# A change to a kernel

A Trainium2 kernel in raw Bass for eight cores. Each change is traced through the code before it is run; then its result is given, and at the end why.

## The inputs

The reference program's inputs, by name, type and shape, before any split over the cores:

~~~text
L0_attn_x: float32 [4, 1024, 256]
L0_attn_Wq: float32 [256, 256]
L0_attn_bq: float32 [256]
L0_attn_Wk: float32 [256, 256]
L0_attn_bk: float32 [256]
L0_attn_Wv: float32 [256, 256]
L0_attn_bv: float32 [256]
L0_attn_W1: float32 [256, 256]
L0_attn_b1: float32 [256]
L0_attn_W2: float32 [1024, 256]
L0_attn_b2: float32 [1024]
L0_attn_W3: float32 [256, 1024]
L0_attn_b3: float32 [256]
L0_ffn_Wq: float32 [256, 256]
L0_ffn_Wk: float32 [256, 256]
L0_ffn_Wv: float32 [256, 256]
L0_ffn_Wo: float32 [256, 256]
L0_ffn_g1: float32 [256]
L0_ffn_b1: float32 [256]
L0_ffn_g2: float32 [256]
L0_ffn_b2: float32 [256]
L0_ffn_Wg: float32 [256, 8]
L0_ffn_W1: float32 [8, 256, 128]
L0_ffn_W2: float32 [8, 128, 256]
~~~

## The kernel

This version passes the check below. Parts that the changes do not touch are left out, as marked.

~~~python
import math
from contextlib import ExitStack
import concourse.bass as bass
from concourse import mybir
ACT = mybir.ActivationFunctionType
ALU = mybir.AluOpType
AX = mybir.AxisListType
F32 = mybir.dt.float32
F32R = mybir.dt.float32r
BF16 = mybir.dt.bfloat16
U32 = mybir.dt.uint32
CORES = 8
P = 128
NB, S, D = 4, 1024, 256
HID = 1024
NH, DK = 16, 16
NE, EH = 8, 128
T = S // P
K = D // P
HALF = 512
C = S // HALF
TH = T // C
M2 = HID // P
LN_EPS = 1e-5
NORM_FLOOR = 1e-24
PARTS = 3
NPOS = 6
STACK = NPOS * DK
SHIFT_ROWS = 2
SLOTS = 4
VW = 32
QUARTER = HALF // 4
class LayerNorm:
    def __init__(self, sb, nc, name, mhalf, groups, once=None, twice=0):
# ... lines 35 to 39 left out
        self.spread = sb(f"{name}_spread", [P, tiles, 2 if twice else 1])
# ... lines 41 to 47 left out
    def moments(self, dve, g):
# ... lines 49 to 54 left out
        for u in self.columns[g]:
            scale, add = ((1.0, LN_EPS), (1.0 + LN_EPS, LN_EPS * LN_EPS))[u]
# ... lines 57 to 70 left out
def three_products(pe, out, w, m, first, last):
    pe.matmul(out, w[0], m[0], start=first, stop=False)
    pe.matmul(out, w[0], m[1], start=False, stop=False)
    return pe.matmul(out, w[1], m[0], start=False, stop=last)
def build(nc, a, out):
    with ExitStack() as ctx:
        def sb(name, shape, dt=F32):
            return ctx.enter_context(nc.sbuf_tensor(name, shape, dt))
        size = {F32: 4, F32R: 4, BF16: 2}
        def region(*layers):
            held, buffers = [], []
            for layer in layers:
                held.append(sum(math.prod(shape[1:]) * size[dt] for _, shape, dt in layer))
            for layer in layers[:-1]:
                with ExitStack() as layer_ctx:
                    buffers += [layer_ctx.enter_context(nc.sbuf_tensor(*buffer)) for buffer in layer]
            buffers += [sb(*buffer) for buffer in layers[-1]]
            if held[-1] < max(held):
                sb(f"{layers[-1][0][0]}_room", [P, (max(held) - held[-1]) // 4])
            return buffers
        def weight_pair(name, shape):
            hi = sb(f"{name}_hi", shape, F32R)
            lo, raw = region([(f"{name}_lo", shape, F32R)], [(f"{name}_raw", shape, F32)])
            return (hi, lo), raw
        def flat(buffer):
            return buffer[:, :, :].rearrange("p a b -> p (a b)")
        def semaphore(name):
            return nc.alloc_semaphore(name)
        ident = sb("ident", [P, P])
        mhalf = sb("minus_half", [P, 2 * T])
        (wqk, wqk_raw), (wv, wv_raw), (w1, w1_raw) = (weight_pair(n, [P, K, w])
                                                      for n, w in (("wqk", 2 * D), ("wv", D), ("w1", D)))
        uqk, uv, uo = wqk, wv, w1
        w2_hi, k_stack = region([("w2_hi", [P, K, HID], F32R)], [("k_stack", [P, SLOTS, S], BF16)])
        w2_lo, w2_raw, q_stack = region([("w2_lo", [P, K, HID], F32R)], [("w2_raw", [P, K, HID], F32)],
                                        [("q_stack", [P, SLOTS, HALF], BF16)])
        w3_hi, o_rows = region([("w3_hi", [P, M2, D], F32R)], [("o_rows", [P, TH, D], F32)])
        w3_lo, w3_raw, *aoT = region([("w3_lo", [P, M2, D], F32R)], [("w3_raw", [P, M2, D], F32)],
                                     [("aoT_hi", [P, K, HALF], F32R), ("aoT_lo", [P, K, HALF], F32R)])
# ... lines 110 to 113 left out
        y_rows = x_in[:, TH:T, :]
        tok = sb("tok", [P, T, D])
        qk, *u2 = region([("qk", [P, T, 2 * D], F32)], [(f"u2_{n}", [P, NE, D], F32R) for n in ("hi", "lo")])
        xn = qk[:, T // 2:T, :].rearrange("p t (u d) -> p (t u) d", u=2)
# ... lines 118 to 125 stand in the diff
                                     [("rows_v", [P, T, D], F32), ("q_parts", [P, K * PARTS, HALF], BF16)])
        *wide, probs = region([(f"wide_{n}", [P, M2, HALF], F32R) for n in ("hi", "lo")],
                              [("probs", [P, 2 * T, HALF], F32)])
        hidden = wide
        oT = [sb(f"oT_{n}", [P, K, HALF], F32R) for n in ("hi", "lo")]
        xfT = oT
        *h1T, rest32, vh, o_out = region([(f"h1T_{n}", [P, K, HALF], F32R) for n in ("hi", "lo")],
                                         [("rest32", [P, K, HALF], F32), ("vh", [P, 2, T, VW], F32),
                                          ("o_out", [P, 2, QUARTER], F32)])
        xf32 = rest32
        f32 = sb("f32", [P, 2, HALF])
        v32 = f32[:, :, :].rearrange("p n (u d) -> p n u d", u=2)
        bias_rows = sb("bias_rows", [P, TH, D])
        bqk_row, bv_row = flat(bias_rows)[:, 0:2 * D], bias_rows[:, 2:4, :]
# ... lines 140 to 144 left out
        neg_hi, neg_lo = (flat(squares)[0:TH, n * P:(n + 1) * P].bitcast(BF16)
# ... lines 146 to 150 left out
        inv_sum = sb("inv_sum", [P, 2, TH])
        banks = ctx.enter_context(nc.psum_tensor("banks", [P, 8, HALF], F32))
        X, Y = 0, 4
        maxima = sb("maxima", [P, 2, TH])
        wg = sb("wg", [P, K, NE])
        col = {n: sb(f"norm_{n}", [P, K]) for n in ("g1", "b1", "g2", "b2")}
        lane = sb("lane", [P, TH, NE])
        gate = sb("gate", [P, TH, NE])
# ... lines 159 to 162 left out
        gap_exp = sb("gap_exp", [P, TH])
        gap_sum = sb("gap_sum", [P, TH])
        share = sb("share", [P, TH, 2])
# ... lines 166 to 174 stand in the diff
                   "W3T": (*w3, w3_raw), "Uqk": (*uqk, wqk_raw), "Uv": (*uv, wv_raw), "U1": (*u1, u1_raw),
                   "U2": (*u2, u2_raw), "Uo": (*uo, w1_raw)}
        loaded = {n: semaphore(f"{n}_loaded") for n in weights}
        turn = {n: i for i, n in enumerate(weights)}
        hi_cut, first_cut, later_cut = (semaphore(f"weights_{n}") for n in ("hi_cut", "first_cut", "later_cut"))
        def load_weights(sp, n):
            sp.dma_start(weights[n][2][:, :, :], a[n].rearrange("(k p) n -> p k n", p=P))\
                .then_inc(loaded[n], 16)
        def cut_weights_hi(act, n):
            hi, lo, raw = weights[n]
            act.wait_ge(loaded[n], 16)
            act.activation(hi[:, :, :], raw[:, :, :], ACT.Copy).then_inc(hi_cut, 1)
        def cut_weights_lo(eng, n):
            hi, lo, raw = weights[n]
            eng.wait_ge(hi_cut, turn[n] + 1)
            eng.tensor_tensor(lo[:, :, :], raw[:, :, :], hi[:, :, :].bitcast(F32), ALU.subtract)\
                .then_inc(later_cut if turn[n] else first_cut, 1)
        def wait_weights(pe, n):
            if turn[n] == 0:
                pe.wait_ge(first_cut, 1)
            else:
                pe.wait_ge(later_cut, turn[n])
        ident_zeroed, ident_ready = semaphore("ident_zeroed"), semaphore("ident_ready")
# ... lines 198 to 208 left out
        xT_ready, xT_hi, xT_lo = (semaphore(f"xT_{n}") for n in ("ready", "hi", "lo"))
# ... lines 210 to 214 left out
        qkT_ready, qkT_hi, qkT_lo = (semaphore(f"qkT_{n}") for n in ("ready", "hi", "lo"))
        tile_ready, f32_done = semaphore("tile_ready"), semaphore("f32_done")
        hi_done, lo_done = semaphore("hi_done"), semaphore("lo_done")
        o_ready, den_inverted, o_done = semaphore("o_ready"), semaphore("den_inverted"), semaphore("o_done")
# ... lines 219 to 225 stand in the diff
        unit_ready = semaphore("unit_ready")
        av_ready, av_copied, vh_ready = semaphore("av_ready"), semaphore("av_copied"), semaphore("vh_ready")
        q_loaded = [semaphore(f"q_loaded{n}") for n in range(SLOTS)]
        k_loaded = [semaphore(f"k_loaded{n}") for n in range(SLOTS)]
        shift_loaded = [semaphore(f"shift_loaded{n}") for n in range(SLOTS)]
        max_ready, max_read = semaphore("max_ready"), semaphore("max_read")
        neg_hi_done = semaphore("neg_hi_done")
        st_ready, exp_done, pv_done = semaphore("st_ready"), semaphore("exp_done"), semaphore("pv_done")
        o_copied = semaphore("o_copied")
# ... lines 235 to 249 stand in the diff
        CUT_H2 = [2 * T + K, 2 * T + 2 * K + M2]
        CUT_A = 2 * (T + K + M2)
        def bank_of(n):
# ... lines 253 to 259 left out
        UNITS = ((1, 0, 0, 2), (1, 1, 0, 3), (0, 0, 0, 0), (0, 1, 0, 1), (1, 0, 1, 2), (1, 1, 1, 3))
        EARLY_UNITS = 4
        AV_BANK = (4, 5, 0, 1)
        unit_stored = [semaphore(f"unit_stored{n}") for n in range(len(UNITS))]
        def unit_parts(n):
# ... lines 265 to 271 stand in the diff
        def transposed_step(j):
            return TH + 1 if j == 0 else step_base(j - 1) + (2 if j - 1 < NH - 2 else 1)
        xb = a["x"].rearrange("(t p) d -> p t d", p=P)
# ... lines 275 to 277 left out
        def _(sp):
            def store_unit(n):
                which, m, c, _ = UNITS[n]
                own = unit_parts(n)
                sources = ((own, own[:, 0:2, :], own[:, 0:1, :]) if which else
                           (own[:, 0:1, :].to_broadcast([P, 3, HALF]), own[:, 1:2, :].to_broadcast([P, 2, HALF]),
                            own[:, 2:3, :]))
                sp.wait_ge(part3_done, n + 1)
                for first, many, src in zip((0, 3, 5), (3, 2, 1), sources):
                    sp.dma_start((q_dram, k_dram)[which][P * m:P * m + P, first:first + many,
                                                         HALF * c:HALF * c + HALF], src).then_inc(unit_stored[n], 16)
            def load_stack(stack, rows, sems, j):
                sp.dma_start(stack[0:STACK, j % SLOTS, :], rows[DK * j:DK * j + DK, :, :]
                             .rearrange("r a s -> (r a) s")).then_inc(sems[j % SLOTS], 16)
            def load_shift(j):
                sp.wait_ge(max_read, transposed_step(j))
                for row, src in ((STACK, neg_hi), (STACK + 1, neg_lo)):
                    sp.dma_start(q_stack[row:row + 1, j % SLOTS, :].rearrange("o (t p) -> o t p", p=P),
                                 src[:, j % 2, :]).then_inc(shift_loaded[j % SLOTS], 16)
            for g, two in enumerate(pairs):
                sp.dma_start(x_in[:, two.start:two.stop, :], xb[:, two.start:two.stop, :]).then_inc(x_loaded[g], 16)
            load_weights(sp, "WqkT")
            for dst, src in ((bqk_row[:, 0:D], a["bq"]), (bqk_row[:, D:2 * D], a["bk"]), (bv_row[:, 0, :], a["bv"]),
                             (bv_row[:, 1, :], a["bv"])):
                sp.dma_start(dst, src.to_broadcast([P, D])).then_inc(consts, 16)
            load_weights(sp, "WvT")
            sp.dma_start(b3_row[:, :], a["b3"].to_broadcast([P, D])).then_inc(consts, 16)
            for dst, src in ((b1_col, "b1"), (b2_col, "b2"), *((col[n], f"f{n}") for n in col)):
                sp.dma_start(dst[:, :], a[src]).then_inc(consts, 16)
            sp.dma_start(wg[:, :, :], a["Ug"].rearrange("(k p) n -> p k n", p=P)).then_inc(consts, 16)
            for n in ("W1T", "W2T", "W3T"):
                load_weights(sp, n)
            sp.wait_ge(v_ready, T // 2)
            for n in ("Uqk", "Uv", "U1"):
                load_weights(sp, n)
            sp.wait_ge(qkT_ready, 4 * K)
            load_weights(sp, "U2")
            sp.wait_ge(tile_ready, CUT_H1[1] + K)
            load_weights(sp, "Uo")
            for n in range(EARLY_UNITS):
                store_unit(n)
            sp.wait_ge(unit_stored[2], 3 * 16)
            sp.wait_ge(tile_ready, CUT_A)
            for j in range(SLOTS):
                load_stack(q_stack, q_dram, q_loaded, j)
            store_unit(4)
            for n in (0, 4):
                sp.wait_ge(unit_stored[n], 3 * 16)
            for j in range(SLOTS):
                load_stack(k_stack, k_dram, k_loaded, j)
                if j == 1:
                    store_unit(5)
            for n in (1, 3, 5):
# ... lines 331 to 336 stand in the diff
                    sp.wait_ge(st_ready, T * (j + 1))
                    load_stack(q_stack, q_dram, q_loaded, j + SLOTS)
                    load_stack(k_stack, k_dram, k_loaded, j + SLOTS)
            for t in range(TH):
                sp.wait_ge(out_done, t + 1)
                sp.dma_start(outb[:, t, :], y_rows[:, t, :]).then_inc(out_stored, 16)
            sp.wait_ge(out_stored, 16 * TH)
        @block.gpsimd
        def _(pool):
            pool.memset(mhalf[:, :], -0.5).then_inc(ident_zeroed, 1)
            pool.memset(ident[:, :], 0.0).then_inc(ident_zeroed, 1)
            pool.wait_ge(ident_zeroed, 2)
            pool.affine_select(out=ident[:, :], in_=ident[:, :], compare_op=ALU.not_equal, fill=1.0, base=0,
                               pattern=[[-1, P]], channel_multiplier=1).then_inc(ident_ready, 1)
# ... lines 351 to 355 left out
            pool.iota(lane[:, :, :], [[0, TH], [1, NE]], base=0, channel_multiplier=0,
                      allow_small_or_imprecise_dtypes=True).then_inc(prepared, 1)
# ... lines 358 to 363 left out
            for n in range(T // 4, T // 2):
                two = slice(2 * n, 2 * n + 2)
                pool.wait_ge(v_hi, n + 1)
                pool.tensor_tensor(v[1][:, two, 0:D], v32[:, n % 2, :, :], v[0][:, two, 0:D].bitcast(F32),
                                   ALU.subtract).then_inc(v_lo_rest, 1)
# ... lines 369 to 376 left out
            pool.memset(k_stack[STACK:STACK + SHIFT_ROWS, :, :], 1.0).then_inc(prepared, 1)
            pool.wait_ge(prepared, 2)
            pool.memset(vh[:, :, :, :], 1.0).then_inc(prepared, 1)
# ... lines 380 to 382 left out
            def third_part(n):
                own = unit_parts(n)
                pool.wait_ge(part2_done, n + 1)
                pool.tensor_tensor(own[:, 2, :], rest32[:, n % 2, :], own[:, 1, :], ALU.subtract)\
# ... lines 387 to 389 left out
            cut_weights_lo(pool, "Uo")
            def head_values(j):
                if j >= 2:
                    pool.wait_ge(pv_done, 4 * (j - 1))
# ... lines 394 to 416 stand in the diff
        def _(act):
            def cut_hi(n, hi):
                act.wait_ge(f32_done, n + 1)
                act.activation(hi, f32[:, n % 2, :], ACT.Copy).then_inc(hi_done, 1)
            def make(n, bank, func, **kw):
# ... lines 422 to 425 left out
                act.activation(f32[:, n % 2, :], banks[:, bank, :], func, **kw).then_inc(f32_done, 1)
            def x_transposed_hi():
                for n in range(2 * K):
                    c, k = divmod(n, K)
                    act.wait_ge(xT_ready, n + 1)
                    act.activation(xT[0][:, k, HALF * c:HALF * c + HALF], banks[:, X + n, :], ACT.Copy)\
                        .then_inc(xT_hi, 1)
            def values_hi(n):
                act.wait_ge(v_biased, n + 1)
                act.activation(v[0][:, 2 * n:2 * n + 2, 0:D], v32[:, n % 2, :, :], ACT.Copy).then_inc(v_hi, 1)
            def qk_transposed_hi(tiles):
                for n in tiles:
                    which, c, k = 1 - n // (C * K), n // K % 2, n % K
                    act.wait_ge(qkT_ready, n + 1)
                    act.activation((qT, kT)[which][0][:, k, HALF * c:HALF * c + HALF], banks[:, Y + n % 4, :],
                                   ACT.Copy).then_inc(qkT_hi, 1)
# ... lines 442 to 451 left out
            def o_transposed_hi(c):
                for k in range(K):
                    act.wait_ge(oT_ready, K * c + k + 1)
                    act.activation(oT[0][:, k, :], banks[:, Y + k, :], ACT.Copy).then_inc(oT_hi, 1)
# ... lines 456 to 507 left out
            def first_part(n):
                which, m, c, bank = UNITS[n]
                act.wait_ge(unit_ready, n + 1)
                act.activation(unit_parts(n)[:, 0, :], banks[:, bank, :], ACT.Copy,
                               scale=1.0 if which else DK ** -0.5).then_inc(part1_done, 1)
            def second_part(n):
                act.wait_ge(rest_done, n + 1)
                act.activation(unit_parts(n)[:, 1, :], rest32[:, n % 2, :], ACT.Copy).then_inc(part2_done, 1)
# ... lines 516 to 534 left out
            cut_weights_hi(act, "Uo")
# ... lines 536 to 541 left out
            def copy_o(j):
# ... lines 543 to 545 left out
                act.activation(o_out[:, j % 2, :], banks[:, PV + j % 2, 0:QUARTER], ACT.Copy).then_inc(o_copied, 1)
            def attention_hi(k):
                act.wait_ge(aoT_ready, k + 1)
                act.activation(aoT[0][:, k, :], banks[:, k, :], ACT.Copy).then_inc(aoT_hi, 1)
            for j in range(NH):
                for kt in range(T):
# ... lines 552 to 560 stand in the diff
                               scale=col["g2"][:, k:k + 1]).then_inc(xf_done, 1)
# ... lines 562 to 580 stand in the diff
                dve.wait_ge(hi_done, n + 1)
                dve.tensor_tensor(lo, f32[:, n % 2, :], hi.bitcast(F32), ALU.subtract).then_inc(lo_done, 1)
            def cut_many(first, tiles, dst):
                for m in tiles:
                    cut_lo(first + m, dst[0][:, m, :], dst[1][:, m, :])
            def attention_rows(c):
                for t in halves[c]:
                    bank = banks[:, (Y, X)[c] + t % 4, :]
                    dve.wait_ge(o_ready, t + 1)
                    dve.reciprocal(rden[:, t:t + 1], bank[:, D:D + 1]).then_inc(den_inverted, 1)
                    dve.wait_ge(den_inverted, t + 1)
                    dve.tensor_scalar(tok[:, t, :], bank[:, 0:D], rden[:, t:t + 1], None, ALU.mult)\
                        .then_inc(o_done, 1)
            def o_transposed_lo(c):
                for k in range(K):
                    dve.wait_ge(oT_hi, K * c + k + 1)
                    dve.tensor_tensor(oT[1][:, k, :], banks[:, Y + k, :], oT[0][:, k, :].bitcast(F32),
                                      ALU.subtract).then_inc(oT_lo, 1)
            def values_biased(n):
# ... lines 600 to 602 left out
                dve.tensor_tensor(v32[:, n % 2, :, :], banks[:, X + n, :].rearrange("p (u d) -> p u d", u=2),
                                  bv_row[:, :, :], ALU.add).then_inc(v_biased, 1)
            def values_lo(n):
                two = slice(2 * n, 2 * n + 2)
                dve.wait_ge(v_hi, n + 1)
                dve.tensor_tensor(v[1][:, two, 0:D], v32[:, n % 2, :, :], v[0][:, two, 0:D].bitcast(F32),
                                  ALU.subtract).then_inc(v_lo, 1)
# ... lines 610 to 614 left out
            def qk_transposed_lo(n):
# ... lines 616 to 619 left out
                dve.tensor_tensor(dst[1][:, k, half], banks[:, Y + n % 4, :], dst[0][:, k, half].bitcast(F32),
                                  ALU.subtract).then_inc(qkT_lo, 1)
# ... lines 622 to 628 left out
            def first_residual(g):
# ... lines 630 to 632 left out
                for t in pairs[g]:
                    dve.wait_ge(h3_normed, t + 1)
                    dve.tensor_tensor(tok[:, t, :], tok[:, t, :], x_in[:, t, :], ALU.add).then_inc(x1_done, 1)
# ... lines 636 to 647 left out
            def unit_rest(n):
                which, m, c, bank = UNITS[n]
# ... lines 650 to 652 left out
                dve.scalar_tensor_tensor(out=rest32[:, n % 2, :], in0=banks[:, bank, :],
                                         scalar=1.0 if which else DK ** -0.5, in1=unit_parts(n)[:, 0, :],
                                         op0=ALU.mult, op1=ALU.subtract).then_inc(rest_done, 1)
# ... lines 656 to 664 left out
            def x_transposed_lo(c):
                half = slice(HALF * c, HALF * c + HALF)
                for k in range(K):
                    dve.wait_ge(xT_hi, K * c + k + 1)
                    dve.tensor_tensor(xT[1][:, k, half], banks[:, X + K * c + k, :], xT[0][:, k, half].bitcast(F32),
                                      ALU.subtract).then_inc(xT_lo, 1)
# ... lines 671 to 682 left out
            for t in range(T):
                dve.wait_ge(qk_ready, t + 1)
                dve.tensor_tensor(qk[:, t, :], banks[:, Y + t % 4, :], bqk_row[:, :], ALU.add).then_inc(qk_biased, 1)
# ... lines 686 to 741 left out
            for t in range(TH):
                ln_z.normalise(dve, t, z[:, t, :], tok[:, t, :]).then_inc(z_done, 1)
# ... lines 744 to 747 left out
            def negated_maxima(j):
# ... lines 749 to 751 left out
                if j >= 2:
                    dve.wait_ge(shift_loaded[(j - 2) % SLOTS], 32 * ((j - 2) // SLOTS + 1))
                dve.tensor_scalar(neg_hi[:, j % 2, :], turned, -1.0, None, ALU.mult).then_inc(neg_hi_done, 1)
                dve.wait_ge(neg_hi_done, j + 1)
                dve.scalar_tensor_tensor(out=neg_lo[:, j % 2, :], in0=turned, scalar=-1.0, in1=neg_hi[:, j % 2, :],
                                         op0=ALU.mult, op1=ALU.subtract).then_inc(max_read, 1)
            def divide_head(j):
# ... lines 759 to 764 stand in the diff
                    .then_inc(o_divided, 1)
            def attention_lo(k):
# ... lines 767 to 772 stand in the diff
            for q in range(TH):
                tile_maximum(1, q, TH + 1 + q + 1)
            for j in range(NH):
                base, more = step_base(j), j + 2 < NH
                if more:
# ... lines 778 to 800 stand in the diff
                ln_m.wait_roots(dve, g)
                for t in some:
                    ln_m.normalise(dve, t, m_rows[:, t, :], z[:, t, :]).then_inc(m_normed, 1)
            for k in range(K):
                dve.wait_ge(xf_hi, k + 1)
                dve.tensor_tensor(xfT[1][:, k, :], xf32[:, k, :], xfT[0][:, k, :].bitcast(F32), ALU.subtract)\
                    .then_inc(xf_lo, 1)
            def after(step):
# ... lines 809 to 814 stand in the diff
            for t in range(TH):
                step(dve.max(top[:, t, :], gate[:, t, :]))
            after(5)
            step(dve.tensor_tensor(gap[:, :], top[:, :, 1], top[:, :, 0], ALU.subtract))
            for t in range(TH):
# ... lines 820 to 825 stand in the diff
            step(dve.reciprocal(share[:, :, 0], gap_sum[:, :]))
            after(13)
            step(dve.tensor_tensor(share[:, :, 1], gap_exp[:, :], share[:, :, 0], ALU.mult))
            for u in range(2):
                step(dve.tensor_tensor(picked[:, u, :, :], lane[:, :, :],
                                       top_lane[:, :, u:u + 1].to_broadcast([P, TH, NE]), ALU.is_equal))
            after(16)
            for u in range(2):
                step(dve.tensor_tensor(weighted[:, u, :, :], picked[:, u, :, :],
# ... lines 835 to 860 stand in the diff
                ln_o.wait_roots(dve, t)
                ln_o.normalise(dve, t, y_rows[:, t, :], y_rows[:, t, :]).then_inc(y_normed, 1)
                dve.wait_ge(y_normed, t + 1)
                dve.tensor_tensor(y_rows[:, t, :], y_rows[:, t, :], tok[:, t, :], ALU.add).then_inc(out_done, 1)
# ... lines 865 to 870 left out
        def _(pe):
            def values(n):
                for u in range(2):
                    t = 2 * n + u
                    wait_weights(pe, "WvT")
                    for k in range(K):
                        mm = three_products(pe, banks[:, X + n, D * u:D * u + D],
# ... lines 878 to 906 left out
            def attend(c):
                for t in halves[c]:
                    bank, q = banks[:, (Y, X)[c] + t % 4, 0:D + 2], t % TH
# ... lines 910 to 956 left out
            def mlp_out(c, tiles):
                wait_weights(pe, "W3T")
                for t in tiles:
                    bank, q = banks[:, (X, Y)[c] + t % 4, 0:D], t % TH
# ... lines 961 to 987 left out
            for t in range(T):
# ... lines 989 to 994 left out
                for k in range(K):
                    mm = three_products(pe, banks[:, Y + t % 4, :], [w[:, k, P * t:P * t + P] for w in xT],
# ... lines 997 to 1012 left out
            hidden_2(0)
            transpose_o(1)
            mlp_out(0, (0, 1))
# ... lines 1016 to 1022 stand in the diff
            def attention_input(c):
                for q in range(TH):
                    t = TH * c + q
                    if c == 1 and q >= 2:
                        fill(Y, FILL_ROWS[q - 2])
# ... lines 1028 to 1030 left out
                    for k in range(K):
                        mm = pe.transpose(banks[:, AX_BANK[c] + k, P * q:P * q + P], a_rows[:, t, P * k:P * k + P],
                                          ident[:, :])
                        if q == TH - 1:
                            mm.then_inc(tile_ready, 1)
            def project_unit(n):
                which, m, c, bank = UNITS[n]
# ... lines 1038 to 1071 left out
            def max_tile(j, q, step):
                slot = j % SLOTS
                if q == 0:
                    pe.wait_ge(q_loaded[slot], 16 * (j // SLOTS + 1))
                    pe.wait_ge(k_loaded[slot], 16 * (j // SLOTS + 1))
# ... lines 1077 to 1089 left out
            def transposed_scores(j, kt):
                n, slot, rows = T * j + kt, j % SLOTS, STACK + SHIFT_ROWS
                if kt == 0:
                    pe.wait_ge(shift_loaded[slot], 32 * (j // SLOTS + 1))
                if n >= 2:
                    pe.wait_ge(exp_done, n - 1)
                pe.matmul(banks[:, ST + n % 2, :], k_stack[0:rows, slot, P * kt:P * kt + P], q_stack[0:rows, slot, :],
                          start=True, stop=True).then_inc(st_ready, 1)
            def weigh_values(j, kt):
                pe.wait_ge(exp_done, T * j + kt + 1)
                if kt == 0:
                    pe.wait_ge(vh_ready, j + 1)
                    if j >= 2:
                        pe.wait_ge(o_divided, j - 1)
                for u in range(4):
                    mm = pe.matmul(banks[VW * u:VW * u + VW, PV + j % 2, 0:QUARTER], vh[:, j % 2, kt, :],
                                   probs[:, (T * j + kt) % (2 * T), QUARTER * u:QUARTER * u + QUARTER],
                                   start=kt == 0, stop=kt == T - 1)
                if kt % 2 == 1:
                    mm.then_inc(pv_done, 1)
            def transpose_head(j):
# ... lines 1111 to 1116 stand in the diff
                mm.then_inc(aoT_ready, 1)
            fill(PV + 1, FILL_LOADS)
            for q in range(TH):
                max_tile(0, q, q + 1)
                fill(PV + 1, FILL_MAXIMA)
            transpose_maxima(0, TH)
            for q in range(TH):
                max_tile(1, q, TH + 1 + q + 1)
                fill(PV + 1, FILL_MAXIMA)
            pe.wait_ge(prepared, 3)
            for j in range(NH):
                base, more = step_base(j), j + 2 < NH
                for kt in range(T):
                    transposed_scores(j, kt)
                    if more and kt == 0:
                        max_tile(j + 2, 0, base + 1)
                    if j + 1 < NH and kt == 1:
                        transpose_maxima(j + 1, base)
                    if more and kt >= 2 and kt % 2 == 0:
                        max_tile(j + 2, kt // 2, base + 2 + kt // 2)
                    if kt >= LAG and kt % 2 == 1:
                        weigh_values(j, kt - LAG)
                        weigh_values(j, kt - LAG + 1)
                    elif j > 0 and kt == 1:
                        weigh_values(j - 1, T - 2)
# ... lines 1142 to 1170 stand in the diff
                    mm = pe.matmul(banks[:, GATE_BANK, NE * t:NE * t + NE], xf32[:, k, P * t:P * t + P], wg[:, k, :],
# ... lines 1172 to 1225 stand in the diff
    f = {n.removeprefix("L0_ffn_"): np.asarray(v) for n, v in inputs.items() if n.startswith("L0_ffn_")}
    arrays = {"WqkT": np.concatenate([a["Wq"].T, a["Wk"].T], axis=1)}
    arrays |= {f"W{n}T": a[f"W{n}"].T for n in "v123"}
    arrays |= {n: a[n].reshape(1, -1) for n in ("bq", "bk", "bv", "b3")}
    arrays |= {n: a[n].reshape(-1, P).T for n in ("b1", "b2")}
    arrays |= {"Uqk": np.concatenate([f["Wq"], f["Wk"]], axis=1), "Uv": f["Wv"], "Uo": f["Wo"], "Ug": f["Wg"]}
# ... lines 1232 to 1234 left out
def kernel(**inputs):
# ... lines 1236 to 1240 left out
    shapes = {n: v.shape for n, v in shared.items()} | {"x": (S, D)}
    aps = {n: nc.dram_tensor(f"in_{n}", shape, F32, kind="ExternalInput").ap() for n, shape in shapes.items()}
    out = nc.dram_tensor("out", [HALF, D], F32, kind="ExternalOutput").ap()
    build(nc, aps, out)
    maps = []
    for core in range(CORES):
# ... lines 1247 to 1251 left out
~~~

## The check

Each version is built for the chip and then run in the instruction-level simulator with its race detector on. The run must end, and the outputs must be finite and agree with the reference within bounds. A version can fail by a data race, a semaphore race, a deadlock, NaN or inf, wrong values, a read of memory that it has not written, or a refusal by the build. The simulator fills memory that was never written with NaN and refuses most reads of bytes that still belong to an earlier tile.

## Change 1, to the kernel above

~~~diff
--- before.py
+++ after.py
@@ -118,8 +118,8 @@
         u2_raw = xn
         (xT, u1_raw) = weight_pair("xT", [P, K, S])
         u1 = xT
-        *qT, k_parts, lifted = region([(f"qT_{n}", [P, K, S], F32R) for n in ("hi", "lo")],
-                                      [("k_parts", [P, K * PARTS, S], BF16)], [("lifted", [P, NE, HALF], F32)])
+        *qT, k_parts, moe_part = region([(f"qT_{n}", [P, K, S], F32R) for n in ("hi", "lo")],
+                                      [("k_parts", [P, K * PARTS, S], BF16)], [("moe_part", [P, 2, 2, D], F32)])
         kT = [sb(f"kT_{n}", [P, K, S], F32R) for n in ("hi", "lo")]
         axT = kT
         *v, rows_v, q_parts = region([(f"v_{n}", [P, T, D + 2], F32R) for n in ("hi", "lo")],
@@ -166,9 +166,7 @@
         picked = sb("picked", [P, 2, TH, NE])
         weighted = sb("weighted", [P, 2, TH, NE])
         cw = sb("cw", [P, TH, NE])
-        cw_pair = sb("cw_pair", [P, TH, 2 * NE], F32R)
-        cwT = flat(uv[0])[0:2 * NE, 0:HALF]
-        spread32, spread = (flat(w)[0:2 * NE, :].rearrange("r (e p) -> r e p", e=NE) for w in (wqk_raw, uqk[1]))
+        wo_last = wqk_raw
         q_dram = nc.dram_tensor("q_rows", [D, NPOS, HALF], BF16).ap()
         k_dram = nc.dram_tensor("k_rows", [D, NPOS, S], BF16).ap()
         weights = {"WqkT": (*wqk, wqk_raw), "WvT": (*wv, wv_raw), "W1T": (*w1, w1_raw), "W2T": (*w2, w2_raw),
@@ -219,7 +217,9 @@
         oT_ready, oT_hi, oT_lo = (semaphore(f"oT_{n}") for n in ("ready", "hi", "lo"))
         h3_ready, h3_biased, h3_normed = semaphore("h3_ready"), semaphore("h3_biased"), semaphore("h3_normed")
         x1_done = semaphore("x1_done")
-        prepared, spread_set = semaphore("buffers_prepared"), semaphore("spread_set")
+        prepared, rows_zeroed = semaphore("buffers_prepared"), semaphore("last_rows_zeroed")
+        wo_last_loaded, last_ready = semaphore("wo_last_loaded"), semaphore("last_heads_ready")
+        wo_added, last_added = semaphore("wo_added"), semaphore("last_heads_added")
         a_normed, z_done = semaphore("a_normed"), semaphore("z_done")
         part1_done, rest_done = semaphore("part1_done"), semaphore("rest_done")
         part2_done, part3_done = semaphore("part2_done"), semaphore("part3_done")
@@ -235,15 +235,12 @@
         o_turned, inv_done, o_divided = semaphore("o_turned"), semaphore("inv_done"), semaphore("o_divided")
         aoT_ready = semaphore("aoT_ready")
         aoT_hi, aoT_lo = semaphore("aoT_hi"), semaphore("aoT_lo")
-        wo_ready, x2_done, m_normed = semaphore("wo_ready"), semaphore("x2_done"), semaphore("m_normed")
+        wo_ready, m_normed = semaphore("wo_ready"), semaphore("m_normed")
         xfT_ready, xf_done, xf_hi, xf_lo = (semaphore(f"xf_{n}") for n in ("ready", "done", "hi", "lo"))
         gate_ready, choose, gap_exp_done = semaphore("gate_ready"), semaphore("choose"), semaphore("gap_exp_done")
-        cw_hi, cw_lo = semaphore("cw_hi"), semaphore("cw_lo")
-        cwT_ready, cwT_copied, cw_spread = semaphore("cwT_ready"), semaphore("cwT_copied"), semaphore("cw_spread")
-        up_ready, up_lifted, up_weighed = semaphore("up_ready"), semaphore("up_lifted"), semaphore("up_weighed")
-        up_hi = semaphore("up_hi")
-        up_lo = [semaphore(f"up_lo{n}") for n in range(2)]
-        down_ready, y_done, y_normed = semaphore("down_ready"), semaphore("y_done"), semaphore("y_normed")
+        up_ready, up_hi, up_lo = semaphore("up_ready"), semaphore("up_hi"), semaphore("up_lo")
+        down_ready, y_summed, y_normed = semaphore("down_ready"), semaphore("y_summed"), semaphore("y_normed")
+        part_scaled, part_added = semaphore("part_scaled"), semaphore("part_added")
         out_done, out_stored = semaphore("out_done"), semaphore("out_stored")
         CUT_P = [0, T]
         CUT_H1 = [2 * T, 2 * T + K + M2]
@@ -265,7 +262,12 @@
             which, m, c, _ = UNITS[n]
             return (q_parts, k_parts)[which][:, PARTS * m:PARTS * m + PARTS, HALF * c:HALF * c + HALF]
         ST, PV, LAG = 4, 6, 3
-        WIDE_BANK, CW_BANK, GATE_BANK, CWT_BANK = 2, (0, 1, 6), 6, 7
+        DIRECT = 2
+        WO_BANK, LAST_BANK = 2, ((0, 1, 0, 1), (4, 5, 6, 3))
+        GATE_BANK, UP_BANK, DOWN_BANK, FINAL_BANK = 6, (7, 0, 1), (2, 4), (7, 0, 1, 4)
+        def last_out(n, t):
+            column = D * (t // 2) if n == 0 else 0
+            return banks[:, LAST_BANK[n][t], column:column + D]
         HEAD0 = 2 * TH + 1
         def step_base(j):
             return HEAD0 + (TH + 1) * j
@@ -331,6 +333,11 @@
                 sp.wait_ge(unit_stored[n], 3 * 16)
             load_shift(0)
             for j in range(NH):
+                if j == SLOTS:
+                    for u in range(TH):
+                        sp.dma_start(wo_last[VW * u:VW * u + DK, :, 0:D],
+                                     a["Uo"][D - DIRECT * DK:D, :].rearrange("(n r) d -> r n d", n=DIRECT))\
+                            .then_inc(wo_last_loaded, 16)
                 if j + 1 < NH:
                     load_shift(j + 1)
                 if j + SLOTS < NH:
@@ -394,23 +401,18 @@
                 pool.tensor_copy(vh[:, j % 2, :, 0:DK], rows_v[:, :, DK * j:DK * j + DK]).then_inc(vh_ready, 1)
             pool.wait_ge(av_copied, T // 2)
             pool.wait_ge(prepared, 3)
+            pool.memset(o_rows[:, :, D - DIRECT * DK:D], 0.0).then_inc(rows_zeroed, 1)
             for j in range(NH):
                 head_values(j)
-            pool.wait_ge(vh_ready, NH)
-            pool.memset(spread32[:, :, :], 0.0).then_inc(spread_set, 1)
-            for n in range(2):
-                pool.wait_ge(spread_set, n + 1)
-                pool.affine_select(out=spread32[:, :, :], in_=spread32[:, :, :], compare_op=ALU.not_equal, fill=1.0,
-                                   base=-NE * n, pattern=[[-1, NE], [0, P]], channel_multiplier=1)\
-                    .then_inc(spread_set, 1)
-            pool.wait_ge(spread_set, 3)
-            pool.tensor_copy(spread[:, :, :], spread32[:, :, :]).then_inc(spread_set, 1)
             for g in range(len(own_pairs)):
                 ln_m.roots(pool, g)
-            for e in range(0, NE, 2):
-                pool.wait_ge(up_hi, e + 1)
-                pool.tensor_tensor(hidden[1][:, e, :], lifted[:, e, :], hidden[0][:, e, :].bitcast(F32), ALU.subtract)\
-                    .then_inc(up_lo[0], 1)
+            late = slice(TH // 2, TH)
+            for e in range(NE - 1):
+                pool.wait_ge(part_scaled, 2 * (e + 1))
+                if e > 0:
+                    pool.wait_ge(part_added, e)
+                pool.tensor_tensor(y_rows[:, late, :], moe_part[:, e % 2, :, :], (y_rows if e else z)[:, late, :],
+                                   ALU.add).then_inc(part_added, 1)
             for t in range(TH):
                 ln_o.roots(pool, t)
         @block.scalar
@@ -552,9 +554,9 @@
                     exponential(j, kt)
                     if kt == LAG and j > 0:
                         copy_o(j - 1)
+                    if (j, kt) in ((NH - 2, 4), (NH - 1, 1)):
+                        attention_hi(j - (NH - 2))
             copy_o(NH - 1)
-            attention_hi(0)
-            attention_hi(1)
             for k in range(K):
                 act.wait_ge(xfT_ready, k + 1)
                 act.activation(xf32[:, k, :], banks[:, k, :], ACT.Identity, bias=col["b2"][:, k:k + 1],
@@ -562,19 +564,25 @@
             for k in range(K):
                 act.wait_ge(xf_done, k + 1)
                 act.activation(xfT[0][:, k, :], xf32[:, k, :], ACT.Copy).then_inc(xf_hi, 1)
-            def lift(e):
+            def expert_hi(e):
                 act.wait_ge(up_ready, e + 1)
-                act.activation(lifted[:, e, :], banks[:, WIDE_BANK + e % 4, :], ACT.Relu).then_inc(up_lifted, 1)
+                act.activation(hidden[0][:, e, :], banks[:, UP_BANK[e % 3], :], ACT.Relu).then_inc(up_hi, 1)
+            def expert_scaled(e):
+                act.wait_ge(down_ready, 2 * (e + 1))
+                if e >= 2:
+                    act.wait_ge(part_added, e - 1)
+                for u in range(2):
+                    act.activation(moe_part[:, e % 2, u, :], banks[:, DOWN_BANK[e % 2] + 1, D * u:D * u + D], ACT.Copy,
+                                   scale=cw[:, 2 + u, e:e + 1]).then_inc(part_scaled, 1)
             act.wait_ge(choose, 6)
             act.activation(gap_exp[:, :], gap[:, :], ACT.Exp).then_inc(gap_exp_done, 1)
+            for e in range(3):
+                expert_hi(e)
             act.wait_ge(choose, 19)
-            act.activation(cw_pair[:, :, 0:NE], cw[:, :, :], ACT.Copy).then_inc(cw_hi, 1)
-            for n in range(NE + 4):
-                if n < NE:
-                    lift(n)
-                if n >= 4:
-                    act.wait_ge(up_weighed, n - 3)
-                    act.activation(hidden[0][:, n - 4, :], lifted[:, n - 4, :], ACT.Copy).then_inc(up_hi, 1)
+            for e in range(NE - 1):
+                expert_scaled(e)
+                if e + 3 < NE:
+                    expert_hi(e + 3)
         @block.vector
         def _(dve):
             def cut_lo(n, hi, lo):
@@ -759,6 +767,8 @@
                 turned = banks[:, PV + j % 2, QUARTER:QUARTER + P].rearrange("p (u r) -> p u r", u=TH)
                 dve.wait_ge(o_turned, j + 1)
                 dve.reciprocal(inv_sum[:, j % 2, :], turned[:, :, DK]).then_inc(inv_done, 1)
+                if j >= NH - DIRECT:
+                    return
                 dve.wait_ge(inv_done, j + 1)
                 dve.tensor_tensor(o_rows[:, :, DK * j:DK * j + DK], turned[:, :, 0:DK],
                                   inv_sum[:, j % 2, :].unsqueeze(2).to_broadcast([P, TH, DK]), ALU.mult)\
@@ -767,6 +777,13 @@
                 dve.wait_ge(aoT_hi, k + 1)
                 dve.tensor_tensor(aoT[1][:, k, :], banks[:, k, :], aoT[0][:, k, :].bitcast(F32), ALU.subtract)\
                     .then_inc(aoT_lo, 1)
+            def add_wo(k, two):
+                rows = z[:, 2 * two:2 * two + 2, :]
+                dve.wait_ge(wo_ready, 2 * k + two + 1)
+                if k > 0:
+                    dve.wait_ge(wo_added, two + 1)
+                dve.tensor_tensor(rows, banks[:, WO_BANK + two, :].rearrange("p (t d) -> p t d", t=2), rows, ALU.add)\
+                    .then_inc(wo_added, 1)
             for q in range(TH):
                 tile_maximum(0, q, q + 1)
             negated_maxima(0)
@@ -778,23 +795,36 @@
                     tile_maximum(j + 2, 0, base + 1)
                 if j + 1 < NH:
                     negated_maxima(j + 1)
+                if j >= NH - 2:
+                    attention_lo(j - (NH - 2))
+                if j == NH - 1:
+                    add_wo(0, 1)
+                    add_wo(1, 0)
                 if more:
                     for q in range(1, TH - 1):
                         tile_maximum(j + 2, q, base + 2 + q)
                 if j > 0:
                     divide_head(j - 1)
+                if j == NH - 2:
+                    dve.wait_ge(z_done, TH)
+                    add_wo(0, 0)
                 if more:
                     tile_maximum(j + 2, TH - 1, base + 1 + TH)
-            attention_lo(0)
+            def last_head_row(n, t):
+                dve.wait_ge(inv_done, NH - DIRECT + n + 1)
+                dve.wait_ge(last_ready, TH * n + t + 1)
+                dve.wait_ge(*((wo_added, K + t // 2 + 1), (last_added, t + 1))[n])
+                dve.scalar_tensor_tensor(out=z[:, t, :], in0=last_out(n, t),
+                                         scalar=inv_sum[:, n, t:t + 1], in1=z[:, t, :], op0=ALU.mult, op1=ALU.add)\
+                    .then_inc(last_added, 1)
+            add_wo(1, 1)
+            for t in range(TH):
+                last_head_row(0, t)
             divide_head(NH - 1)
-            attention_lo(1)
-            dve.wait_ge(z_done, TH)
             for g, some in enumerate(own_pairs):
                 for t in some:
-                    dve.wait_ge(wo_ready, t + 1)
-                    dve.tensor_tensor(z[:, t, :], banks[:, WIDE_BANK + t, 0:D], z[:, t, :], ALU.add)\
-                        .then_inc(x2_done, 1)
-                    dve.wait_ge(x2_done, t + 1)
+                    last_head_row(1, t)
+                    dve.wait_ge(last_added, TH + t + 1)
                     ln_m.tile_stats(dve, t, z[:, t, :])
                 ln_m.moments(dve, g)
             for g, some in enumerate(own_pairs):
@@ -809,6 +839,11 @@
                 dve.wait_ge(choose, step)
             def step(instruction):
                 instruction.then_inc(choose, 1)
+            def expert_lo(e):
+                dve.wait_ge(up_hi, e + 1)
+                dve.scalar_tensor_tensor(out=hidden[1][:, e, :], in0=banks[:, UP_BANK[e % 3], :], scalar=0.0,
+                                         in1=hidden[0][:, e, :].bitcast(F32), op0=ALU.max, op1=ALU.subtract)\
+                    .then_inc(up_lo, 1)
             dve.wait_ge(gate_ready, 1)
             step(dve.tensor_copy(gate[:, :, :], banks[:, GATE_BANK, 0:TH * NE].rearrange("p (t e) -> p t e", e=NE)))
             after(1)
@@ -820,6 +855,7 @@
                 step(dve.max_index(top_at[:, t, :], top[:, t, :], gate[:, t, :]))
             after(10)
             step(dve.tensor_copy(top_lane[:, :, :], top_at[:, :, 0:2]))
+            expert_lo(0)
             dve.wait_ge(gap_exp_done, 1)
             step(dve.tensor_scalar(gap_sum[:, :], gap_exp[:, :], 1.0, None, ALU.add))
             after(12)
@@ -835,26 +871,26 @@
                                        share[:, :, u:u + 1].to_broadcast([P, TH, NE]), ALU.mult))
             after(18)
             step(dve.tensor_tensor(cw[:, :, :], weighted[:, 0, :, :], weighted[:, 1, :, :], ALU.add))
-            dve.wait_ge(cw_hi, 1)
-            dve.tensor_tensor(cw_pair[:, :, NE:2 * NE], cw[:, :, :], cw_pair[:, :, 0:NE].bitcast(F32), ALU.subtract)\
-                .then_inc(cw_lo, 1)
-            dve.wait_ge(cwT_ready, 1)
-            dve.tensor_copy(cwT[:, :], banks[0:2 * NE, CWT_BANK, :]).then_inc(cwT_copied, 1)
-            def hidden_lo(e):
-                dve.wait_ge(up_hi, e + 1)
-                dve.tensor_tensor(hidden[1][:, e, :], lifted[:, e, :], hidden[0][:, e, :].bitcast(F32), ALU.subtract)\
-                    .then_inc(up_lo[1], 1)
-            for e in range(NE):
-                dve.wait_ge(up_lifted, e + 1)
-                dve.wait_ge(cw_spread, e + 1)
-                dve.tensor_tensor(lifted[:, e, :], lifted[:, e, :], banks[:, CW_BANK[e % 3], :], ALU.mult).then_inc(up_weighed, 1)
-                if e >= 2 and e % 2 == 0:
-                    hidden_lo(e - 1)
-            hidden_lo(NE - 1)
+            after(19)
+            def expert_row(e, t, bank, column, ready):
+                dve.wait_ge(down_ready, ready)
+                if e > 0:
+                    dve.wait_ge(y_summed, 2 * (e - 1) + min(t, 1) + 1)
+                if t >= 2:
+                    dve.wait_ge(part_added, e)
+                dve.scalar_tensor_tensor(out=y_rows[:, t, :], in0=banks[:, bank, column:column + D],
+                                         scalar=cw[:, t, e:e + 1], in1=(y_rows if e else z)[:, t, :],
+                                         op0=ALU.mult, op1=ALU.add).then_inc(y_summed, 1)
+            expert_lo(1)
+            expert_lo(2)
+            for e in range(NE - 1):
+                for t in range(2):
+                    expert_row(e, t, DOWN_BANK[e % 2], D * t, 2 * e + 1)
+                if e + 3 < NE:
+                    expert_lo(e + 3)
             def output_moments(t):
-                dve.wait_ge(down_ready, t + 1)
-                dve.tensor_tensor(y_rows[:, t, :], banks[:, WIDE_BANK + t, 0:D], z[:, t, :], ALU.add).then_inc(y_done, 1)
-                dve.wait_ge(y_done, t + 1)
+                expert_row(NE - 1, t, FINAL_BANK[t], 0, 2 * (NE - 1) + t + 1)
+                dve.wait_ge(y_summed, 2 * (NE - 1) + t + 1)
                 ln_o.tile_stats(dve, t, y_rows[:, t, :])
                 ln_o.moments(dve, t)
             def output_rows(t):
@@ -1016,7 +1052,7 @@
             hidden_1(1)
             mlp_out(0, (2, 3))
             hidden_2(1)
-            FILL_ROWS, FILL_LOADS, FILL_MAXIMA = (8, 3), 38, 3
+            FILL_ROWS, FILL_LOADS, FILL_MAXIMA, FILL_TAIL = (8, 3), 38, 3, (14, 3, 5)
             def fill(bank, many):
                 for _ in range(many):
                     pe.matmul(banks[:, bank, :], uqk[0][:, 0, 0:P], uqk[0][:, 1, :], start=True, stop=True)
@@ -1111,6 +1147,22 @@
                 pe.wait_ge(o_copied, j + 1)
                 pe.transpose(banks[:, PV + j % 2, QUARTER:QUARTER + P], o_out[:, j % 2, :], ident[:, :])\
                     .then_inc(o_turned, 1)
+            def last_head(n):
+                pe.wait_ge(wo_last_loaded, 16 * TH)
+                for u in range(TH):
+                    if n == 0 and u >= 2:
+                        pe.wait_ge(last_ready, u - 1)
+                    pe.matmul(last_out(n, u), o_out[VW * u:VW * u + DK, n, :], wo_last[VW * u:VW * u + DK, n, 0:D],
+                              start=True, stop=True).then_inc(last_ready, 1)
+            def wo_rows(k, two):
+                pe.wait_ge(aoT_lo, k + 1)
+                if k > 0:
+                    pe.wait_ge(wo_added, two + 1)
+                for t in (2 * two, 2 * two + 1):
+                    mm = three_products(pe, banks[:, WO_BANK + two, D * (t % 2):D * (t % 2) + D],
+                                        [w[:, k, P * t:P * t + P] for w in aoT], [m[:, k, :] for m in uo],
+                                        True, True)
+                mm.then_inc(wo_ready, 1)
             def transpose_o_rows(k):
                 for u in range(TH):
                     mm = pe.transpose(banks[:, k, P * u:P * u + P], o_rows[:, u, P * k:P * k + P], ident[:, :])
@@ -1142,29 +1194,41 @@
                         weigh_values(j - 1, T - 1)
                     if kt == T - 3 and j > 0:
                         transpose_head(j - 1)
-                    if kt == T - 1 and j == NH - 1:
+                    if (j, kt) == (NH - 2, LAG):
                         pe.wait_ge(max_read, transposed_step(NH - 1))
-                        pe.wait_ge(o_divided, NH // K)
                         transpose_o_rows(0)
+                    if (j, kt) == (NH - 2, T - 1):
+                        wait_weights(pe, "Uo")
+                        wo_rows(0, 0)
+                    if (j, kt) == (NH - 1, 0):
+                        pe.wait_ge(rows_zeroed, 1)
+                        pe.wait_ge(o_divided, NH - DIRECT)
+                        transpose_o_rows(1)
+                    if (j, kt) == (NH - 1, 1):
+                        wo_rows(0, 1)
+                    if (j, kt) == (NH - 1, 4):
+                        wo_rows(1, 0)
+                    if (j, kt) == (NH - 1, 6):
+                        wo_rows(1, 1)
+                    if (j, kt) == (NH - 1, T - 1):
+                        last_head(0)
             for kt in range(T - 2, T):
                 weigh_values(NH - 1, kt)
             transpose_head(NH - 1)
-            pe.wait_ge(o_divided, NH)
-            transpose_o_rows(1)
-            wait_weights(pe, "Uo")
             pe.wait_ge(exp_done, NH * T)
-            pe.wait_ge(aoT_lo, K)
-            for t in range(TH):
-                for k in range(K):
-                    mm = three_products(pe, banks[:, WIDE_BANK + t, 0:D], [w[:, k, P * t:P * t + P] for w in aoT],
-                                        [m[:, k, :] for m in uo], k == 0, k == K - 1)
-                mm.then_inc(wo_ready, 1)
+            pe.wait_ge(inv_done, NH - 1)
+            pe.wait_ge(wo_added, 2 * K)
+            last_head(1)
+            fill(WO_BANK, FILL_TAIL[0])
             for q in range(TH):
+                if q == 2:
+                    fill(WO_BANK, FILL_TAIL[1])
                 pe.wait_ge(m_normed, q + 1)
                 for k in range(K):
                     mm = pe.transpose(banks[:, k, P * q:P * q + P], m_rows[:, q, P * k:P * k + P], ident[:, :])
                     if q == TH - 1:
                         mm.then_inc(xfT_ready, 1)
+            fill(WO_BANK, FILL_TAIL[2])
             pe.wait_ge(xf_done, K)
             for t in range(TH):
                 for k in range(K):
@@ -1172,54 +1236,32 @@
                                    start=k == 0, stop=k == K - 1)
             mm.then_inc(gate_ready, 1)
             def expert_up(e):
-                if e < 4:
-                    pe.wait_ge(x2_done, e + 1)
-                else:
-                    pe.wait_ge(up_lifted, e - 3)
+                if e >= 3:
+                    pe.wait_ge(up_lo, e - 2)
                 for k in range(K):
-                    mm = three_products(pe, banks[:, WIDE_BANK + e % 4, :], [w[:, k, EH * e:EH * e + EH] for w in u1],
+                    mm = three_products(pe, banks[:, UP_BANK[e % 3], :], [w[:, k, EH * e:EH * e + EH] for w in u1],
                                         [m[:, k, :] for m in xfT], k == 0, k == K - 1)
                 mm.then_inc(up_ready, 1)
-            pe.wait_ge(spread_set, 4)
-            def spread_weights(e):
-                if e >= 3:
-                    pe.wait_ge(up_weighed, e - 2)
-                pe.matmul(banks[:, CW_BANK[e % 3], :], spread[:, e, :], cwT[:, :], start=True, stop=True)\
-                    .then_inc(cw_spread, 1)
+            def expert_down(e):
+                pe.wait_ge(up_lo, e + 1)
+                if e >= 2:
+                    pe.wait_ge(y_summed, 2 * (e - 1))
+                    pe.wait_ge(part_scaled, 2 * (e - 1))
+                for t in range(TH):
+                    bank, column = ((DOWN_BANK[e % 2] + t // 2, D * (t % 2)), (FINAL_BANK[t], 0))[e == NE - 1]
+                    mm = three_products(pe, banks[:, bank, column:column + D], [h[:, e, P * t:P * t + P] for h in hidden],
+                                        [w[:, e, :] for w in u2], True, True)
+                    if t % 2 == 1 or e == NE - 1:
+                        mm.then_inc(down_ready, 1)
             wait_weights(pe, "U1")
             pe.wait_ge(xf_lo, K)
             for e in range(3):
                 expert_up(e)
-            pe.wait_ge(cw_lo, 1)
-            for t in range(TH):
-                mm = pe.transpose(banks[0:2 * NE, CWT_BANK, P * t:P * t + P], cw_pair[:, t, :].bitcast(F32), ident[:, :])
-            mm.then_inc(cwT_ready, 1)
-            expert_up(3)
-            expert_up(4)
-            pe.wait_ge(cwT_copied, 1)
-            for e in range(3):
-                spread_weights(e)
-            for e in range(5, NE):
-                expert_up(e)
-                spread_weights(e - 2)
-            for e in range(NE - 2, NE):
-                spread_weights(e)
-            LAST = 4
             wait_weights(pe, "U2")
-            pe.wait_ge(up_lifted, NE)
-            def expert_down(e, t):
-                return three_products(pe, banks[:, WIDE_BANK + t, 0:D], [h[:, e, P * t:P * t + P] for h in hidden],
-                                      [w[:, e, :] for w in u2], e == 0, e == NE - 1)
-            for e in range(NE - LAST):
-                pe.wait_ge(up_lo[e % 2], e // 2 + 1)
-                for t in range(TH):
-                    expert_down(e, t)
-            for e in range(NE - LAST, NE):
-                pe.wait_ge(up_lo[e % 2], e // 2 + 1)
-            for t in range(TH):
-                for e in range(NE - LAST, NE):
-                    mm = expert_down(e, t)
-                mm.then_inc(down_ready, 1)
+            for e in range(NE):
+                expert_down(e)
+                if e + 3 < NE:
+                    expert_up(e + 3)
 def layout(inputs):
     import numpy as np
     a = {n.removeprefix("L0_attn_"): np.asarray(v) for n, v in inputs.items() if n.startswith("L0_attn_")}
~~~

### Trace

1. Hunks in order.
   - `lifted` becomes `moe_part` [P,2,2,D].
   - `cw_pair`, `cwT`, `spread` go; `wo_last = wqk_raw`.
   - Semaphores are replaced; bank tables and `last_out` are added.
   - SP loads four copies of the last 32 rows of Uo.
   - Pool zeroes `o_rows` columns 224..255, drops the spread work and adds expert parts.
   - ACT moves `attention_hi` into the head loop and gets `expert_hi`, `expert_scaled`.
   - DVE gets `add_wo`, `last_head_row`, `expert_lo`, `expert_row`; `divide_head` returns early for heads 14 and 15.
   - PE gets `last_head`, `wo_rows`, tail fills, and a per-expert `expert_down`.

2. Region. Layers hold 16384, 12288 and 4096 bytes per partition. `region` adds a room buffer of 12288 bytes, so nothing later can slide under qT. No space growth.

3. Does `wo_last` overwrite live bytes? It overlays `uqk[1]`. At SP trip j=4, trip 3 has already waited `st_ready >= 32`. Those matmuls follow the unit projections on PE, and the Trainium skill (TensorE page) states that MATMULs complete in program order. The fills read only `uqk[0]`, the separate hi buffer. Shapes: destination [16,2,256]; source rows 224+16n+r as [16,2,256], heads 14 and 15. Only rows 32u..32u+15 are written and only those are read. PE waits 16*TH = 64, the full total.

4. Zeroed rows. `o_rows` overlays `w3_hi`. Pool reaches the memset after `av_copied >= 4`, all value pairs of the second attention, whose input comes through the layer norms from the mlp output. DVE writes columns 0..223, Pool 224..255. PE waits `rows_zeroed >= 1` and `o_divided >= 14` before `transpose_o_rows(1)`.

5. The removed wait `o_divided >= NH // K`: is head 7 divided before `transpose_o_rows(0)` at (14,3)? In that same kt, `weigh_values(14, 0)` comes first and waits `o_divided >= 13`. Closed. Bank 0 must be free of maxima: `transposed_step(15)` = step_base(14)+1 = 79+1 = 80, the last `max_read`, after all tile maxima. That covers bank 2 and 3 for `wo_rows` too.

6. With only 14 increments of `o_divided`, does anything wait for more? `weigh_values(15,0)` wants 14, the transpose wants 14, and the old wait for 16 is removed.

7. Deadlock around heads 14 and 15.
   - DVE j=14: negated_maxima(15), attention_lo(0) needs ACT (14,4), which needs PE (14,3). PE there needs `max_read` 80, already given.
   - Then divide_head(13) needs PE (14,5); add_wo(0,0) needs PE (14,7), which needs `aoT_lo` 1.
   - DVE j=15: attention_lo(1) needs ACT (15,1), which needs PE (15,0), which needs `o_divided` 14, given in j=14.
   - add_wo(0,1) needs PE (15,1); add_wo(1,0) needs PE (15,4) with `aoT_lo` 2 and `wo_added` 1; divide_head(14) needs PE (15,5).
   - PE (15,6) needs `wo_added` 2, given before. add_wo(1,1) comes after.
   No cycle.

8. `wo_added` order is (0,0),(0,1),(1,0),(1,1) = 1..4. PE (1,0) waits 1 and (1,1) waits 2, each the previous reader of its bank. `last_head_row(0,t)` waits K+t//2+1 = 3,3,4,4. `last_head_row(1,t)` waits `last_added >= t+1`, the same row. Stats wait 5+t. In `wo_rows` two groups share a bank, but the first closes before the second start clears bits, and a start clears bits only, not data (PSUM page of the Trainium skill).

9. `last_head` uses row tiles 0,32,64,96 with 16 rows. Do different row tiles meet in a bank, which that skill's PSUM page calls a collision? n=0: banks 0,1,0,1; u=2 waits `last_ready >= 1`, u=3 waits 2. n=1: banks 4,5,6,3, all distinct. The old contents of banks 0 and 1 were read before `aoT_lo` 2. Banks 4,5: `exp_done >= 128`. Bank 6: `inv_done >= 15`, with copy_o(14) before it. Bank 3: `wo_added >= 4`. `o_out` slot 0 is head 14, slot 1 head 15; transpose_head waited `o_copied` 15 and 16. Row 32u+r against wo_last row r gives query block u, scaled by `inv_sum[:, n, t]`: the algebra holds.

10. Fills in bank 2 follow `wo_added >= 4`. The m_rows transposes into banks 0,1 follow `m_normed`, after `last_head_row`. Gate bank 6 was read by row (1,2) before that. Bank 7: `inv_done` 16 precedes `m_normed` on the DVE chain.

11. Choose counts: 1 copy, 4 max → 5, gap 6, index 10, lane 11, sum 12, reciprocal 13, share 14, picked 16, weighted 18, cw 19. `expert_lo(0)` sits after 11 and needs `up_hi` 1; ACT needs only choose 6 before it. No cycle.

12. Experts. `expert_up(3)` waits `up_lo` 1, the reader of bank 7. Down e=0 uses 2,3; e=1 4,5; e=2 waits `y_summed` 2 and `part_scaled` 2. `down_ready` is 2e+1, 2e+2. DVE reads bank 2 while PE writes bank 3: separate banks; ACT reads bank 3 or 5 only after 2(e+1). e=7 increments to 15..18, matching 2*7+t+1. Final banks 7,0,1 are up banks of e=6,7,5, all read at `up_lo` 8; bank 4 was e=5's, freed by `y_summed` 12. Bank 4 is not in e=6's pair 2,3.

13. `moe_part`: ACT e=2 waits `part_added >= 1`, Pool's read of slot 0. Pool e waits `part_scaled` 2(e+1) and its own previous add. Pool ends at 7; DVE t≥2 waits `part_added >= 7`. `y_summed` before e=7 is 14; waits are 13,14,14,14. Rows 0,1 belong to DVE, rows 2,3 to Pool until then. Pool has no PSUM operand.

14. Circular wait in the expert loop? DVE expert_lo(3) needs ACT hi(3), after scaled(0), needing down(0) on PE, needing only `up_lo` 1; up(3) follows down(0). The last, hi(7), follows scaled(4), needing `part_added` 3 from Pool. It flows.

15. Legality. `expert_lo` takes one PSUM input and one SBUF input; max(x,0)-hi equals the remainder of the relu. `hidden` overlays `probs`, whose last PE read precedes `up_ready`. ACT Copy with a [P,1] scale pointer: the skill's ScalarE page allows a per-partition scale. The fp32 pair in `last_head` matches in dtype.

16. Forecast. The riskiest new access is the set of row-tiled matmuls into shared banks 0 and 1, closed by `pe.wait_ge(last_ready, u - 1)`. Next is the write of bank 6, closed by `inv_done >= NH - 1`. The residual risk lies in left-out aliases of `wqk_raw` and `m_rows`. A pass is expected.

Verdict before the run: it passes the check (chance of passing: 86 in 100).

### Result

The version failed with a data race.

~~~text
PsumBankConflict: PSUM bank conflict (core 0): DVE READ(banks) and the earlier PE WRITE(banks) both use PSUM bank 0, partitions 0-31, and nothing orders them: the earlier instruction is PE instruction #1797 and engine DVE is only synchronized with PE instructions through #1795.
Prior Instruction I-4443 :  PE Matmult wait:S[last_heads_ready]>=1 out=[dt.float32@banks_set+256:[[4096, 128], [1, 256]]] in=[dt.float32@wqk_raw_set+65536:[[1024, 16], [1, 256]], dt.float32@o_out_set+16384:[[256, 16], [1, 128]]] start_tensor_calc=True stop_tensor_calc=True tile_size=(32, 128) tile_position=(64, 0)  update:S[last_heads_ready]++1
Current Instruction I-1833 : DVE TensorScalarPtr wait:S[wo_added]>=3 out=[dt.float32@bias_rows_set:[[1024, 128], [1, 256]]] in=[dt.float32@banks_set:[[4096, 128], [1, 256]], dt.float32@inv_sum_set:[[8, 128], [1, 1]], dt.float32@bias_rows_set:[[1024, 128], [1, 256]]] op0=AluOpType.mult reverse0=False op1=AluOpType.add reverse1=False apply_transpose=False is_tensor_scalar_addr=False is_scalar_tensor_tensor=True is_tensor_tensor_scan=False negate_second_output=False  update:S[last_heads_added]++1
~~~

## Trying a fix

The DVE instruction reads bank 0 from column 0, waits `wo_added` >= 3 and updates `last_heads_added`: it is `last_head_row(0, 0)`. The PE write, #1797, has tile position (64, 0), output offset 256 and wait `last_heads_ready` >= 1: it is u=2 of `last_head(0)`. DVE is synchronised through #1795, which is u=0, because `TH * n + t + 1` gives 1. The increment of u=0 releases both the DVE read and u=2. `LAST_BANK[0]` puts both in bank 0, and separate columns do not prevent the conflict. Row 1 and u=3 meet in bank 1 in the same way. The DVE wait added by the change counts only its own matmul. A repair must finish all writes to these shared banks before the first read. Raising the wait at the reader keeps the bank layout; for n=1 the four banks differ, so those counts may stay.

~~~diff
--- before.py
+++ after.py
@@ -813,5 +813,5 @@
             def last_head_row(n, t):
                 dve.wait_ge(inv_done, NH - DIRECT + n + 1)
-                dve.wait_ge(last_ready, TH * n + t + 1)
+                dve.wait_ge(last_ready, TH + t + 1 if n else TH)
                 dve.wait_ge(*((wo_added, K + t // 2 + 1), (last_added, t + 1))[n])
                 dve.scalar_tensor_tensor(out=z[:, t, :], in0=last_out(n, t),
~~~

With `last_ready` >= 4, DVE reads banks 0 and 1 only after u=2 and u=3 have written them. All four increments of `last_head(0)` come from PE, which needs no `last_added` for them, so no wait cycle arises. The increments of `last_head(1)` follow the counted ones on PE, and its rows still wait for 5 to 8. The main risk is a second fault that this one hid in the tail or the expert loop; their printed counts agree. Chance of passing: 84 in 100.

The patched version passed the check.

The run confirms that waiting for `TH` at n=0 removes the reported conflict; the patched version was not run on a chip. It cures the fault. "A repair must finish all writes to these shared banks before the first read" is too strong: row 0 shares bank 0 only with u=2, so count 3 would do. The patch gives up the allowed overlap of that read with u=3's write to bank 1. The other printed counts show no place to mend.

## Why change 1 failed

The rule, in the message and on the Trainium skill's PSUM page, is that two engines must be ordered per bank and quadrant, even for disjoint columns. Before the change each of these rows had its own bank, `WIDE_BANK + t`, and DVE waited `wo_ready >= t + 1`, so a count per row was enough.

By that page an overlap on a chip raises `PSUM_COLLISION` and mostly corrupts the read, so a chip run whose accesses overlap is harmed (not run).

The trace in hindsight. Step 9 went wrong. Of the new accesses that share banks 0 and 1 it asked only "do different row tiles meet in a bank" and closed with "u=2 waits `last_ready >= 1`, u=3 waits 2". That orders PE against PE. It left the DVE reader out.

Listing who each value of `last_ready` releases would have shown it. Step 12 compared reader and writer in this way for the first expert banks ("separate banks"), but step 9 did not.

Step 8 took up the DVE waits of `last_head_row` but checked only `wo_added` and `last_added`, never the `last_ready` line. Step 16 named the right matmuls as riskiest and repeated the insufficient closure.

The recounts in steps 2, 8, 11, 12 and 13 agree with the printed code. The patched version changes none of them.

To carry over. When several matmul outputs with per-output increments share a PSUM bank, check the reader released by each count against every later PE write to that bank in the same quadrants. A wait that serializes PE row tiles does not order the other engine's read, and disjoint columns do not help.
